# Per-head attention softmax batched over both channel halves, value-bias columns split out of the attention stage, and the rotation stage reordered with part of its eviction moved to ScalarE

A Trainium2 kernel in Tile, reviewed for correctness before it was run.

## The reference

~~~python
import numpy as np
import jax
import jax.numpy as jnp
def _softmax(x, axis=-1):
    return jax.nn.softmax(x, axis=axis)
def _gelu(x):
    return jax.nn.gelu(x, approximate=True)
def _silu(x):
    return jax.nn.silu(x)
def _sigmoid(x):
    return jax.nn.sigmoid(x)
def _layernorm(x, axis=-1, eps=1e-5):
    m = jnp.mean(x, axis=axis, keepdims=True)
    v = jnp.var(x, axis=axis, keepdims=True)
    return (x - m) / jnp.sqrt(v + eps)
def _scatter_add(tgt, idx, src, axis=0):
    return tgt.at[idx].add(src)
def _segment_sum(src, seg, n):
    return jax.ops.segment_sum(src, seg, n)
kernel_name = 'mk_conv_preact_d2_conv_nchw256_c8e142'
def setup_inputs(seed: int = 0):
    np.random.seed(seed)
    _w = jnp.asarray
    def _rec_inputs():
        import jax
        import jax.numpy as jnp
        _gk = jax.random.key(seed)
        x = -0.0003482 + 1 * jax.random.normal(jax.random.fold_in(_gk, 1), (8, 256, 96, 96), jnp.float32)
        return x
    x = _rec_inputs()
    def _L0_conv_setup():
        import jax, jax.numpy as jnp
        import numpy as np
        NUM_HEADS = 8
        EPS = 1e-12
        def pconv(x, w, b=None):
            y = jnp.einsum('bchw,oc->bohw', x, w)
            if b is not None:
                y = y + b[None, :, None, None]
            return y
        def l2_normalize_lastdim(z):
            n = jnp.sqrt(jnp.sum(jnp.real(z * jnp.conj(z)), axis=-1, keepdims=True))
            return z / jnp.maximum(n, EPS)
        key = jax.random.key(seed)
        ks = jax.random.split(key, 9)
        b, c, h, w = (8, 256, 96, 96)
        scale = 0.02
        x = jax.random.normal(ks[0], (b, c, h, w), dtype=jnp.float32)
        w1 = jax.random.normal(ks[1], (c, c), dtype=jnp.float32) * scale
        b1 = jax.random.normal(ks[2], (c,), dtype=jnp.float32) * scale
        w2 = jax.random.normal(ks[3], (c, c), dtype=jnp.float32) * scale
        b2 = jax.random.normal(ks[4], (c,), dtype=jnp.float32) * scale
        w3 = jax.random.normal(ks[5], (c, c), dtype=jnp.float32) * scale
        b3 = jax.random.normal(ks[6], (c,), dtype=jnp.float32) * scale
        w_out = jax.random.normal(ks[7], (c, c), dtype=jnp.float32) * scale
        temperature = jnp.ones((NUM_HEADS, 1, 1), dtype=jnp.float32)
        return {'x': x, 'w1': w1, 'b1': b1, 'w2': w2, 'b2': b2, 'w3': w3, 'b3': b3, 'w_out': w_out, 'temperature': temperature}
    _L0_conv_all = _L0_conv_setup()
    _L0_conv_in = {k: v for k, v in _L0_conv_all.items() if k in ('w1', 'b1', 'w2', 'b2', 'w3', 'b3', 'w_out', 'temperature', )}
    del _L0_conv_all
    def _L1_conv_setup():
        import jax, jax.numpy as jnp
        import numpy as np
        EPS = 1e-06
        key = jax.random.key(seed)
        ks = jax.random.split(key, 7)
        B, C, H, W = (8, 256, 128, 128)
        ratio = 8
        d = C // ratio
        x = jax.random.normal(ks[0], (B, C, H, W), dtype=jnp.float32)
        Wq = jax.random.normal(ks[1], (d, C), dtype=jnp.float32) * 0.05
        bq = jax.random.normal(ks[2], (d,), dtype=jnp.float32) * 0.05
        Wk = jax.random.normal(ks[3], (d, C), dtype=jnp.float32) * 0.05
        bk = jax.random.normal(ks[4], (d,), dtype=jnp.float32) * 0.05
        Wv = jax.random.normal(ks[5], (C, C), dtype=jnp.float32) * 0.05
        bv = jax.random.normal(ks[6], (C,), dtype=jnp.float32) * 0.05
        return {'x': x, 'Wq': Wq, 'bq': bq, 'Wk': Wk, 'bk': bk, 'Wv': Wv, 'bv': bv}
    _L1_conv_all = _L1_conv_setup()
    _L1_conv_in = {k: v for k, v in _L1_conv_all.items() if k in ('Wq', 'bq', 'Wk', 'bk', 'Wv', 'bv', )}
    del _L1_conv_all
    return {
        "x": x,
        "L0_conv_w1": _L0_conv_in["w1"],
        "L0_conv_b1": _L0_conv_in["b1"],
        "L0_conv_w2": _L0_conv_in["w2"],
        "L0_conv_b2": _L0_conv_in["b2"],
        "L0_conv_w3": _L0_conv_in["w3"],
        "L0_conv_b3": _L0_conv_in["b3"],
        "L0_conv_w_out": _L0_conv_in["w_out"],
        "L0_conv_temperature": _L0_conv_in["temperature"],
        "L1_conv_Wq": _L1_conv_in["Wq"],
        "L1_conv_bq": _L1_conv_in["bq"],
        "L1_conv_Wk": _L1_conv_in["Wk"],
        "L1_conv_bk": _L1_conv_in["bk"],
        "L1_conv_Wv": _L1_conv_in["Wv"],
        "L1_conv_bv": _L1_conv_in["bv"],
    }
def reference(x, L0_conv_w1, L0_conv_b1, L0_conv_w2, L0_conv_b2, L0_conv_w3, L0_conv_b3, L0_conv_w_out, L0_conv_temperature, L1_conv_Wq, L1_conv_bq, L1_conv_Wk, L1_conv_bk, L1_conv_Wv, L1_conv_bv):
    import jax
    import jax.numpy as jnp
    def _L0_conv_ref(x, w1, b1, w2, b2, w3, b3, w_out, temperature):
        import jax, jax.numpy as jnp
        import numpy as np
        NUM_HEADS = 8
        EPS = 1e-12
        def pconv(x, w, b=None):
            y = jnp.einsum('bchw,oc->bohw', x, w)
            if b is not None:
                y = y + b[None, :, None, None]
            return y
        def l2_normalize_lastdim(z):
            n = jnp.sqrt(jnp.sum(jnp.real(z * jnp.conj(z)), axis=-1, keepdims=True))
            return z / jnp.maximum(n, EPS)
        b, c, h, w = x.shape
        head = NUM_HEADS
        cp = c // head
        hw = h * w
        q_f = jnp.fft.fft2(pconv(x, w1, b1), axes=(-2, -1))
        k_f = jnp.fft.fft2(pconv(x, w2, b2), axes=(-2, -1))
        v_f = jnp.fft.fft2(pconv(x, w3, b3), axes=(-2, -1))
        q_f = q_f.reshape(b, head, cp, hw)
        k_f = k_f.reshape(b, head, cp, hw)
        v_f = v_f.reshape(b, head, cp, hw)
        q_f = l2_normalize_lastdim(q_f)
        k_f = l2_normalize_lastdim(k_f)
        attn = jnp.einsum('bhcn,bhdn->bhcd', q_f, k_f) * temperature[None].astype(q_f.dtype)
        attn = jax.lax.complex(jax.nn.softmax(jnp.real(attn), axis=-1), jax.nn.softmax(jnp.imag(attn), axis=-1))
        out = jnp.einsum('bhcd,bhdn->bhcn', attn, v_f)
        out = jnp.abs(jnp.fft.ifft2(out, axes=(-2, -1)))
        out = out.reshape(b, c, h, w)
        return pconv(out, w_out)
    def _L1_conv_ref(x, Wq, bq, Wk, bk, Wv, bv):
        import jax, jax.numpy as jnp
        import numpy as np
        EPS = 1e-06
        B, C, H, W = x.shape
        N = H * W
        xf = x.reshape(B, C, N)
        q = jax.nn.softplus(jnp.einsum('dc,bcn->bnd', Wq, xf) + bq)
        k = jax.nn.softplus(jnp.einsum('dc,bcn->bdn', Wk, xf) + bk[None, :, None])
        v = jnp.einsum('ec,bcn->ben', Wv, xf) + bv[None, :, None]
        attn_map = jnp.einsum('bdn,ben->bde', k, v)
        k_sum = jnp.sum(k, axis=-1) + EPS
        norm = 1.0 / jnp.einsum('bnd,bd->bn', q, k_sum)
        out = jnp.einsum('bnd,bde,bn->ben', q, attn_map, norm)
        return out.reshape(B, C, H, W)
    def _gn(v, G=32, eps=1e-5):
        B_, C_, H_, W_ = v.shape
        g = v.reshape(B_, G, C_ // G, H_, W_)
        m = jnp.mean(g, axis=(2, 3, 4), keepdims=True)
        s = jnp.var(g, axis=(2, 3, 4), keepdims=True)
        return ((g - m) / jnp.sqrt(s + eps)).reshape(v.shape)
    def _ln_c(v, eps=1e-6):
        m = jnp.mean(v, axis=1, keepdims=True)
        s = jnp.var(v, axis=1, keepdims=True)
        return (v - m) / jnp.sqrt(s + eps)
    def _ln_t(v, eps=1e-5):
        m = jnp.mean(v, axis=-1, keepdims=True)
        s = jnp.var(v, axis=-1, keepdims=True)
        return (v - m) / jnp.sqrt(s + eps)
    def _to_tokens(v):
        B_, C_, H_, W_ = v.shape
        return v.reshape(B_, C_, H_ * W_).transpose(0, 2, 1)
    def _from_tokens(t, like):
        B_, C_, H_, W_ = like.shape
        return t.transpose(0, 2, 1).reshape(B_, C_, H_, W_)
    x = x + _L0_conv_ref(_gn(x), L0_conv_w1, L0_conv_b1, L0_conv_w2, L0_conv_b2, L0_conv_w3, L0_conv_b3, L0_conv_w_out, L0_conv_temperature)
    x = x + _L1_conv_ref(_gn(x), L1_conv_Wq, L1_conv_bq, L1_conv_Wk, L1_conv_bk, L1_conv_Wv, L1_conv_bv)
    return x
~~~

## The kernel before

This version passed the check below.

Parts that the change does not touch are left out, as marked.

~~~python
from contextlib import ExitStack
from math import pi, sin
import concourse.bass as bass
import concourse.tile as tile
from concourse import mybir
from concourse.masks import make_identity
from concourse._compat import with_exitstack
F32 = mybir.dt.float32
AF = mybir.ActivationFunctionType
ALU = mybir.AluOpType
AX = mybir.AxisListType
P = 128
KC = 2
HEAD = 32
D = 32
ROWS = 8
TR = 6
T0 = 4
NZ = 33
NH = 8
GN_EPS = 1e-5
NORM_EPS = 1e-12
KSUM_EPS = 1e-6
@with_exitstack
def two_layer_kernel(ctx: ExitStack, tc: tile.TileContext, x, w1t, b1, w2t, b2, w3, b3, wot, temp,
                     wqt, bq, wkt, bk, wvt, bv, gavg, gmat, tmat, out):
    nc = tc.nc
    B, C, H, W = x.shape
    HW = H * W
    NT = H // ROWS
    TW = ROWS * W
    CH = 384
    PR = CH // W
    NC = HW // CH
    NB = 4
    NS = NC // NB
    assert C == KC * P and H == W and TW == 2 * CH and NT == 2 * NS and NC == 2 * NT and W <= P and H % TR == 0
    const = ctx.enter_context(tc.tile_pool(name="const", bufs=1))
    one = ctx.enter_context(tc.tile_pool(name="one", bufs=1))
    two = ctx.enter_context(tc.tile_pool(name="two", bufs=2))
    three = ctx.enter_context(tc.tile_pool(name="three", bufs=3))
    ring = ctx.enter_context(tc.tile_pool(name="ring", bufs=4))
    psum = ctx.enter_context(tc.tile_pool(name="psum", bufs=5, space=bass.MemoryType.PSUM))
    dram = ctx.enter_context(tc.tile_pool(name="dram", bufs=1, space=bass.MemoryType.DRAM))
    pacc = ctx.enter_context(tc.tile_pool(name="pacc", bufs=3, space=bass.MemoryType.PSUM))
    x_v = x.rearrange("b (k p) h w -> b p k (h w)", p=P)
    out_v = out.rearrange("b (k p) h w -> b p k (h w)", p=P)
    arenas = [const.tile([P, KC, HW], F32, name=f"arena{i}") for i in range(2)]
# ... lines 49 to 66 left out
    def acc_tile(name):
        return pacc.tile([P, 512], F32, tag="acc", name=name)
    def ring_tile(name):
        return ring.tile([P, 6 * C], F32, tag="ring", name=name)
    def ps_tile(name):
        return psum.tile([P, 512], F32, tag="ps", name=name)
# ... lines 73 to 87 left out
    ident = const.tile([P, P], F32, name="ident")
    make_identity(nc, ident)
    ones = const.tile([P, P], F32, name="ones")
    nc.vector.memset(ones, 1.0)
    mask4 = const.tile([P, D + 4], F32, name="mask4")
    nc.vector.memset(mask4, 0.0)
    gsel = const.tile([P, NZ, 4], F32, name="gsel")
    nc.vector.memset(gsel, 0.0)
    esel = const.tile([P, 4], F32, name="esel")
# ... lines 97 to 102 left out
    rep4 = const.tile([P, P], F32, name="rep4")
    sel8 = const.tile([P, 8 * D], F32, name="sel8")
    NX = 6
    xT = const.tile([P, NX, 2, C + 2], F32, name="xT")
# ... lines 107 to 110 left out
    at = const.tile([P, KC, NZ + 3, NH], F32, name="at")
    nc.vector.memset(at, 0.0)
    gavg_sb = const.tile([P, P], F32, name="gavg_sb")
# ... lines 114 to 116 left out
    pw = const.tile([P, 4], F32, name="pw")
# ... lines 118 to 128 left out
    hw2 = const.tile([P, 1], F32, name="hw2")
# ... lines 130 to 132 left out
    epsb = const.tile([P, 1], F32, name="epsb")
    nc.vector.memset(epsb, GN_EPS)
    wo = const.tile([P, KC, C], F32, name="wo")
    wo_v = wot.rearrange("(n q) o -> q n o", q=HEAD)
    wkq0 = const.tile([P, KC, 2, D], F32, name="wkq0")
    for c, v in enumerate((wkt, wqt)):
        nc.scalar.dma_start(out=wkq0[:, :, c, :], in_=v.rearrange("(k p) o -> p k o", p=P))
    b12 = const.tile([P, 2, P], F32, name="b12")
    b3col = const.tile([P, KC], F32, name="b3col")
    bkq4 = const.tile([P, 2], F32, name="bkq4")
    tcol = const.tile([P, KC], F32, name="tcol")
# ... lines 144 to 160 left out
    csn = const.tile([P, 3, H], F32, name="csn")
    N = H // 2
# ... lines 163 to 168 left out
    rt = dram.tile([H, 2 * W], F32, name="rt")
    rb = dram.tile([H, 2 * W], F32, name="rb")
    rx = dram.tile([H // TR, W, TR, W + 1], F32, name="rx")
    xtd = dram.tile([2, (H // 2 - PR * T0 + 1) * W, C], F32, name="xtd")
    def tables():
# ... lines 174 to 196 left out
        load_small()
    def window(h, n, back):
        v = (rb if back else rt)[h:h + n, 0 if back else 1:]
        return bass.AP(v.tensor, v.offset, [[1, W], [2 * W, n], [1, W]])
# ... lines 201 to 205 left out
    def new_stats(name):
        return two.tile([P, KC, NC, 6], F32, tag="st", name=name)
    def channels(st, name):
        mv = two.tile([P, KC, 2], F32, tag="mv", name=f"mv_{name}")
# ... lines 210 to 212 left out
    def group_norm(mv, name):
# ... lines 214 to 218 left out
        dm = two.tile([P, KC], F32, tag="dm", name=f"dm_{name}")
        nc.vector.tensor_sub(dm, mv[:, :, 0], pm[:, 0:KC])
        dv = two.tile([P, KC], F32, tag="dv", name=f"dv_{name}")
        nc.scalar.activation(dv, dm, AF.Square)
        nmean = two.tile([P, KC], F32, tag="nmean", name=f"nmean_{name}")
# ... lines 224 to 226 left out
        sd = two.tile([P, KC], F32, tag="sd", name=f"sd_{name}")
        nc.scalar.activation(sd, pv[:, 0:KC], AF.Sqrt, bias=epsb)
        rstd = two.tile([P, KC], F32, tag="rstd", name=f"rstd_{name}")
# ... lines 230 to 235 left out
    def pair_sums(b):
# ... lines 237 to 247 left out
        w0 = one.tile([P, KC, H + 1], F32, tag="ys", name=f"w0_{b}")
# ... lines 249 to 263 left out
        back = three.tile([P, TR * (W + 1)], F32, tag="tm", name=f"back_{b}")[:, 0:2 * C].rearrange(
# ... lines 265 to 293 left out
        for i, (t, j) in enumerate(steps):
            front, both = ahead
            pt = ps_tile(f"eoT_{b}_{t}_{j}").rearrange("p (c n) -> p c n", c=2)
            for k in range(KC):
                nc.tensor.transpose(pt[:, 0, k * P:(k + 1) * P], front[:, k], ident)
                nc.tensor.transpose(pt[:, 1, k * P:(k + 1) * P], back[:, i % 2, k], ident)
            nc.scalar.activation(both, pt, AF.Copy, scale=pw[:, j:j + 1])
            evicted[0] = both
            if b and t >= T0:
                for c in range(2):
                    nc.sync.dma_start(out=turned(c, PR * t, 1 + P * j)[0:P], in_=both[:, c])
            eo = sum_slot()[:, :, 0:C]
            if i + 1 < len(steps):
                ahead = turn_back(i + 1)
            pool = (j if t < 5 else i < 13) if b and i < len(steps) - 5 else None
            for c, (op, on_pool) in enumerate(((ALU.add, nc.gpsimd.tensor_add), (ALU.subtract, nc.gpsimd.tensor_sub))):
                if pool or pool is None and c:
                    on_pool(eo[:, c], both[:, 0], both[:, 1])
                else:
                    nc.vector.scalar_tensor_tensor(eo[:, c], in0=pt[:, 0], scalar=pw[:, j:j + 1], in1=both[:, 1],
                                                   op0=ALU.mult, op1=op)
            if pending is not None:
                products(*pending, first, False)
                first = False
            pending = (eo, P)
            if j in (1, 2):
                stats_chunk(st0, b, 2 * (NT - 1 - t) + j - 1)
            if (t, j) == (0, 1):
                wl = ring_tile(f"wl_{b}").rearrange("p (k o) -> p k o", k=KC)
                for o, v in enumerate((w1t, w2t, w3)):
                    nc.sync.dma_start(out=wl[:, :, o * C:(o + 1) * C], in_=v.rearrange("(k p) o -> p k o", p=P))
            if b and (t, j) == (T0, 2):
                n = H // 2 - PR * T0
                pt = ps_tile(f"w0T_{b}")
                col = xts[-2][:, 0, 0]
                for k in range(KC):
                    nc.tensor.transpose(pt[0:H + 1 - PR * T0, k * P:(k + 1) * P], w0[:, k, PR * T0:H + 1], ident)
                nc.scalar.copy(col[0:H + 1 - PR * T0], pt[0:H + 1 - PR * T0, 0:C])
                for c in range(2):
                    o = c * (H // 2 + 1)
                    nc.sync.dma_start(out=xtd[c].rearrange("(h w) n -> h w n", w=W)[0:n, 0], in_=col[o:o + n])
            yield
        s0[b] = channels(st0, f"a{b}"), acc, products, pending, wl
    y0 = {}
    m0 = {}
    def attention(b):
        mv, acc, products, pending, wl = s0.pop(b)
        w12, w3n = wl[:, :, 0:2 * C], wl[:, :, 2 * C:3 * C]
        products(*pending, False, True)
        nmean, rstd, dm = yield from group_norm(mv, f"a{b}")
        scr = [ring_tile(f"scr{i}_{b}") for i in range(3)]
        dmm = two.tile([P, KC, 2], F32, tag="dmm", name=f"dmm_{b}")
        for c, v in enumerate((dm, mv[:, :, 0])):
            nc.vector.tensor_mul(dmm[:, :, c], v, rstd)
        CW = 3 * P
        odd = scr[2][:, 4 * C:4 * C + CW]
        nc.scalar.copy(odd, acc[1][:, 0:CW])
        cov = scr[2][:, 0:4 * C].rearrange("p (c n) -> p c n", c=2)
        nc.vector.tensor_add(cov[:, 0, 0:CW], acc[0][:, 0:CW], odd)
        nc.vector.tensor_sub(cov[:, 1, 0:CW], acc[0][:, 0:CW], odd)
        yield 4
        pb = ps_tile(f"qkm_{b}")
        for k in range(KC):
            for m in range(KC):
                nc.tensor.matmul(pb[32 * m:32 * m + 2, 0:2 * P], lhsT=dmm[:, k, :],
                                 rhs=w12[:, k, :].rearrange("p (c n) -> p c n", c=2)[:, :, m * P:(m + 1) * P],
                                 start=(k == 0), stop=(k == KC - 1), skip_group_check=True)
        yield 1
        qkm = [scr[1][32 * m:32 * m + 2, 0:6 * P].rearrange("p (i c n) -> p i c n", i=3, c=2) for m in range(KC)]
        for m in range(KC):
            nc.vector.tensor_add(qkm[m][:, 0], b12[32 * m:32 * m + 2],
                                 pb[32 * m:32 * m + 2, 0:2 * P].rearrange("p (c n) -> p c n", c=2))
            nc.vector.tensor_scalar_mul(qkm[m][:, 1], qkm[m][:, 0], hw2[32 * m:32 * m + 2])
            nc.vector.tensor_mul(qkm[m][:, 2], qkm[m][:, 0], qkm[m][:, 1])
        pt = ps_tile(f"covT_{b}")
        nc.tensor.transpose(pt[:, 0:P], cov[:, 1, P:2 * P], ident)
        nc.scalar.copy(cov[:, 1, CW:CW + P], pt[:, 0:P])
        nc.vector.tensor_scalar_mul(cov[:, 0, 0:P], cov[:, 0, 0:P], rstd[:, 0:1])
        nc.vector.tensor_scalar(cov[:, 0, P:2 * P], cov[:, 0, P:2 * P], scalar1=rstd[:, 0:1], scalar2=2.0,
# ... lines 373 to 376 left out
        def block(c, k, m):
            i = (0, 1, 3, 2)[2 * k + m] * P
            return cov[:, c, i:i + P]
        yield 2
        prod = scr[0][:, 0:4 * C].rearrange("p (k n) -> p k n", k=KC)
        for m in range(KC):
            pv = ps_tile(f"cw_{b}_{m}")
            for k in range(m + 1):
                nc.tensor.matmul(pv, lhsT=block(0, k, m), rhs=w12[:, k, :], start=(k == 0), stop=(k == m))
            nc.vector.scalar_tensor_tensor(prod[:, m, :], in0=pv, scalar=rstd[:, m:m + 1], in1=w12[:, m, :],
                                           op0=ALU.mult, op1=ALU.mult)
            r = slice(32 * m, 32 * m + 2)
            part = prod[r, 0, :].rearrange("p (c n) -> p c n", c=2)[:, :, m * P:(m + 1) * P]
            nc.vector.tensor_add(part, part, qkm[m][:, 2])
            yield 1
        pu = ps_tile(f"cw2_{b}")
        for m in range(KC):
            for k in range(KC):
                nc.tensor.matmul(pu[:, m * C:(m + 1) * C], lhsT=block(1, k, m), rhs=w12[:, k, C:2 * C],
                                 start=(k == 0), stop=(k == KC - 1))
        cw2 = scr[2][:, 4 * C:6 * C].rearrange("p (k n) -> p k n", k=KC)
        for m in range(KC):
            nc.scalar.activation(cw2[:, m, :], pu[:, m * C:(m + 1) * C], AF.Copy, scale=rstd[:, m:m + 1])
        yield 2
        lg = [acc_tile(f"lg{m}_{b}")[:, 0:P] for m in range(KC)]
        for m in range(KC):
            r = slice(m * P, (m + 1) * P)
            for k in range(KC):
                nc.tensor.matmul(lg[m], lhsT=w12[:, k, r], rhs=cw2[:, k, r], start=(k == 0), stop=False)
            nc.tensor.matmul(lg[m], lhsT=qkm[m][:, 1, 0], rhs=qkm[m][:, 0, 1], start=False, stop=True)
            yield 1
        pk = ps_tile(f"ssk_{b}")
        for k in range(KC):
            nc.tensor.matmul(pk[:, 0:C], lhsT=ones, rhs=prod[:, k, C:2 * C], start=(k == 0), stop=(k == KC - 1))
        rk = scr[0][:, 4 * C:5 * C]
        nc.scalar.activation(rk, pk[:, 0:C], AF.Sqrt, scale=0.5 * HW)
        nc.vector.tensor_scalar_max(rk, rk, NORM_EPS)
        nc.vector.reciprocal(rk, rk)
        yield 1
        pq = ps_tile(f"ssq_{b}")
        for m in range(KC):
            r = slice(m * P, (m + 1) * P)
            for k in range(KC):
                nc.tensor.matmul(pq[:, m:m + 1], lhsT=prod[:, k, r], rhs=ones[:, 0:1], start=(k == 0), stop=(k == KC - 1))
        rq = one.tile([P, KC], F32, tag="rq", name=f"rq_{b}")
        nc.scalar.activation(rq, pq[:, 0:KC], AF.Sqrt, scale=0.5 * HW)
        nc.vector.tensor_scalar_max(rq, rq, NORM_EPS)
        nc.vector.reciprocal(rq, rq)
        nc.vector.scalar_tensor_tensor(rq, in0=rq, scalar=0.5 * HW, in1=tcol, op0=ALU.mult, op1=ALU.mult)
        yield 4
        for m in range(KC):
            l = two.tile([P, HEAD], F32, tag="l", name=f"l_{b}_{m}")
            for j in range(4):
                s = slice(32 * j, 32 * j + 32)
                nc.vector.tensor_mul(l[s, :], lg[m][s, s], rk[s, m * P + 32 * j:m * P + 32 * j + 32])
            nc.vector.tensor_scalar_mul(l, l, rq[:, m:m + 1])
            nmax = two.tile([P, 1], F32, tag="nmax", name=f"nmax_{b}_{m}")
            nc.vector.reduce_max(nmax, l, axis=AX.X, negate=True)
            ssum = two.tile([P, 1], F32, tag="ssum", name=f"ssum_{b}_{m}")
            nc.scalar.activation(l, l, AF.Exp, bias=nmax, accum_out=ssum)
            nc.vector.reciprocal(ssum, ssum)
            sbd = scr[0][:, 5 * C + m * P:5 * C + (m + 1) * P]
            nc.gpsimd.memset(sbd, 0.0)
            for j in range(4):
                s = slice(32 * j, 32 * j + 32)
                nc.vector.tensor_scalar_mul(sbd[s, s], l[s, :], ssum[s, :])
            yield (8, 4)[m]
            pa = ps_tile(f"at_{b}_{m}")
            nc.tensor.matmul(pa[:, 0:4 * NZ], lhsT=sbd, rhs=gsel.rearrange("p n h -> p (n h)"), start=True, stop=True)
            nc.vector.tensor_copy(at[:, m, 0:NZ, 4 * m:4 * m + 4], pa[:, 0:4 * NZ].rearrange("p (n h) -> p n h", h=4))
            nc.vector.tensor_add(at[:, m, 16, 4 * m:4 * m + 4], esel, pa[:, 64:68])
        yield 1
        pg = ps_tile(f"b3_{b}")
        atf = at.rearrange("p m n h -> p m (n h)")
        for c in range(3):
            for j, r in enumerate(blocks(c)):
                for k in range(KC):
                    nc.tensor.matmul(pg[r, c:c + 1], lhsT=columns(atf, k, c, j), rhs=b3col[:, k:k + 1],
                                     start=(c == 0 and k == 0), stop=(k == KC - 1), skip_group_check=True)
        beta = one.tile([P, 3], F32, tag="beta", name=f"beta_{b}")
        nc.vector.tensor_copy(beta, pg[:, 0:3])
        yield 1
        MZ = (NZ + 3) * NH
        mz = one.tile([P, KC, MZ], F32, tag="wbig", name=f"mz_{b}")
        nc.gpsimd.memset(mz[:, :, NZ * NH:MZ], 0.0)
        for k in range(KC):
            pm = ps_tile(f"mz_{b}_{k}")
            for m in range(KC):
                nc.tensor.matmul(pm[:, 0:NZ * NH], lhsT=w3n[:, m, k * P:(k + 1) * P],
                                 rhs=at[:, m, 0:NZ].rearrange("p n h -> p (n h)"), start=(m == 0), stop=(m == KC - 1))
            nc.vector.tensor_scalar_mul(mz[:, k, 0:NZ * NH], pm[:, 0:NZ * NH], rstd[:, k:k + 1])
            yield 1
        m0[b] = mz, nmean, beta
    def columns(t, k, c, j):
        return t[:, k, c * P:(c + 1) * P] if c < 2 else t[:, k, 2 * P:2 * P + 32]
    def blocks(c):
        return [slice(0, P)] if c < 2 else [slice(32 * j, 32 * j + 32) for j in range(4)]
    def rotate(b):
        y = image(y_of(b))
        ys = one.tile([P, KC, H + 1], F32, tag="ys", name=f"ys_{b}")
        def spilled(h):
            return b > 0 and PR * T0 <= h < H - PR * T0 and h != H // 2
        def load_r(h):
            tm = three.tile([P, TR * (W + 1)], F32, tag="tm", name=f"tm_{b}_{h}")[0:W].rearrange("p (r w) -> p r w", r=TR)
            turned = H // 2 <= h < H - PR * T0
            if b > turned:
                nc.sync.dma_start(out=tm, in_=rx[h // TR])
                return tm
            lo = 0
            while lo < TR:
                back = h + lo > H // 2 and spilled(h + lo)
                hi = lo + 2
                while hi < TR and back == (h + hi > H // 2 and spilled(h + hi)):
                    hi += 2
                nc.sync.dma_start(out=tm[:, lo:hi, 0:W], in_=window(h + lo, hi - lo, back))
                lo = hi
            nc.gpsimd.tensor_copy(tm[:, :, W:W + 1], csn[0:W, 2, h:h + TR].unsqueeze(2))
            if b == turned:
                nc.sync.dma_start(out=rx[h // TR], in_=tm)
            return tm
        pieces = [TR * i for i in (15, 14, 3, 4, 0, 5, 6, 8, 7, 9, 1, 10, 11, 13, 12, 2)]
        order = [h + r for h in pieces for r in range(0, TR, 2)]
        xts = {}
        def fetch(i):
            if i < len(order) and spilled(order[i]):
                xts[i] = xT[:, i % NX]
                h = order[i]
                c = h > H // 2
                rows = turned(c, H - h - 1 if c else h, 0)[0:2 * W]
                nc.sync.dma_start(out=xts[i][0:W, :, 0:C], in_=rows.rearrange("(r w) n -> w r n", w=W))
        def step(h, due, xt=None):
            if h is not None:
                pt = ps_tile(f"xr_{b}_{h}")
            if due is not None:
                g, gt, tm = due
                back = g > H // 2 and spilled(g)
                pu = ps_tile(f"y_{b}_{g}")
            for r in range(2):
                for k in range(KC):
                    if h is not None and h + r:
                        o = x_col(h + r)
                        nc.tensor.transpose(pt[0:W, r * C + k * P:r * C + (k + 1) * P], x_of(b)[:, k, o:o + W], ident)
                    if due is not None and g + r:
                        o = (r * KC + k) * (W + 1)
                        nc.tensor.matmul(pu[:, o:o + W + 1], lhsT=gt[0:W, 1 - r if back else r, k * P:(k + 1) * P], rhs=tm[:, g % TR + r, :],
                                         start=True, stop=True)
            if due is not None:
                src = pu[:, 0:2 * KC * (W + 1)].rearrange("p (r k w) -> p k w r", r=2, k=KC)
                r = 0 if g else 1
                nc.vector.tensor_copy(ys[:, :, g + r:g + 2], src[:, :, W, r:2])
                nc.vector.tensor_copy(y[:, :, :, g + r:g + 2], src[:, :, 0:W, r:2] if back else src[:, :, W - 1::-1, r:2])
            if h is not None:
                r = 0 if h else 1
                nc.scalar.copy(xt[0:W, r:2, 0:C], pt[0:W, r * C:2 * C].rearrange("p (r n) -> p r n", n=C))
        tms = [load_r(g) for g in pieces[0:3]]
        pieces = pieces[3:]
        pending = []
        for i, h in enumerate(order):
            if i % (TR // 2) == 0:
                tm = tms.pop(0)
            if i % (TR // 2) == 2 and i > 2 and pieces:
                tms.append(load_r(pieces.pop(0)))
            if i == len(order) - TR:
                o = x_col(0)
                nc.gpsimd.tensor_copy(y[:, :, :, 0], x_of(b)[:, :, o:o + W])
                nc.gpsimd.memset(ys[:, :, 0:1], 0.0)
            if not spilled(h):
                xts[i] = xT[:, i % NX]
            step(None if spilled(h) else h, pending.pop(0) if len(pending) == 2 else None, xts[i])
            pending.append((h, xts.pop(i), tm))
            fetch(i + 3)
            yield
        for p in pending:
            step(None, p)
        y0[b] = ys
    st1s, kxt = {}, {}
    def images(b):
        mz, nmean, beta = m0.pop(b)
        ys = y0.pop(b)
        x, y = x_of(b), y_of(b)
        nc.vector.tensor_copy(ys[:, :, H:H + 1], nmean.unsqueeze(2))
        pg = ps_tile(f"zs_{b}")
        for c in range(3):
            for j, r in enumerate(blocks(c)):
                for k in range(KC):
                    mm = nc.tensor.matmul(pg[r, c * (H + 1):(c + 1) * (H + 1)], lhsT=columns(mz, k, c, j), rhs=ys[:, k, :],
                                          start=(c == 0 and k == 0), stop=(k == KC - 1), skip_group_check=True)
                    if c or k:
                        tc.keep_in_program_order(mm)
        nc.vector.tensor_add(beta.unsqueeze(2), beta.unsqueeze(2),
                             pg[:, 0:3 * (H + 1)].rearrange("p (c h) -> p c h", c=3)[:, :, H:H + 1])
        sg = [xT[:, 1, 1, 0:H], xT[:, 1, 1, H:2 * H], xT[:, 2, 0, 0:H]]
        for c in range(3):
            nc.vector.scalar_tensor_tensor(sg[c], in0=csn[:, 1, :], scalar=beta[:, c:c + 1],
                                           in1=pg[:, c * (H + 1):c * (H + 1) + H], op0=ALU.mult, op1=ALU.add)
        tab = [xT[:, 0, c, 0:2 * H].rearrange("p (t h) -> p t h", t=2) for c in range(2)]
        tab16 = xT[:, 1, 0, 0:H]
        for i, (c, o, op) in enumerate(((0, 1, ALU.add), (0, 1, ALU.subtract), (1, 0, ALU.subtract), (1, 0, ALU.add))):
            nc.vector.scalar_tensor_tensor(tab[i // 2][:, i % 2, :], in0=csn[:, 0, :], scalar=beta[:, c:c + 1], in1=sg[o],
                                           op0=ALU.mult, op1=op)
        nc.vector.tensor_scalar_mul(tab16, csn[:, 0, :], beta[:, 2:3])
        nc.vector.tensor_mul(sg[2], sg[2], sg[2])
        kxt[b] = [three.tile([P, TR * (W + 1)], F32, tag="tm", name=f"xt{i}_{b}")[:, 0:2 * (C + 2)].rearrange(
            "p (j n) -> p j n", j=2) for i in range(2)]
        for t in (*kxt[b], *(xT[:, i] for i in range(4))):
            nc.gpsimd.memset(t[:, :, C:C + 2], 1.0)
        st1 = new_stats(f"st1_{b}")
        def x_chunk(i):
            return 2 * (NT - 1 - i) if i < NT else 2 * (i - NT) + 1
        def apply(out, k, c, j, i):
            o = 0
            for h, n in chunk_rows(x_chunk(i)):
                mm = nc.tensor.matmul(out[:, o:o + n * W], lhsT=columns(mz, k, c, j), rhs=y[:, k, h * W:(h + n) * W],
                                      start=(k == 0 and o == 0), stop=(k == KC - 1), skip_group_check=True)
                if o and k == 0:
                    tc.keep_in_program_order(mm)
                o += n * W
        def project(i, e):
            c = x_chunk(i)
            n = slice(c * CH, (c + 1) * CH)
            for m in range(KC):
                po = acc_tile(f"po_{b}_{i}_{m}")
                for k in range(KC):
                    nc.tensor.matmul(po[:, 0:CH], lhsT=wo[:, k, m * P:(m + 1) * P], rhs=e[:, k, :],
                                     start=(k == 0), stop=(k == KC - 1))
                nc.vector.tensor_add(x[:, m, n], x[:, m, n], po[:, 0:CH])
            stats_chunk(st1, b, c)
        pending = []
        for i in range(NC):
            if i % 8 == 0:
                v16 = []
                p16 = [ps_tile(f"z16_{b}_{i + t}") for t in (0, 4)]
                for t in range(2):
                    for k in range(KC):
                        for j, r in enumerate(blocks(2)):
                            apply(p16[t][r], k, 2, j, i + 4 * t + j)
                for t in range(2):
                    v = two.tile([P, CH], F32, tag="v16", name=f"v16_{b}_{i + 4 * t}")
                    v3 = v.rearrange("p (q h) -> p q h", h=H)
                    nc.vector.tensor_add(v3, p16[t][:, 0:CH].rearrange("p (q h) -> p q h", h=H),
                                         tab16.unsqueeze(1).to_broadcast([P, PR, H]))
                    nc.scalar.activation(v, v, AF.Square)
                    nc.gpsimd.tensor_add(v3, v3, sg[2].unsqueeze(1).to_broadcast([P, PR, H]))
                    v16.append(v)
            if b + 1 < B and i % 2 and 3 <= i <= NT + 1:
                load_x(b + 1, NT - 1 - (i - 3) // 2)
            e = ring_tile(f"e_{b}_{i}").rearrange("p (t n) -> p t n", t=4)
            for c in range(2):
# ... lines 625 to 627 left out
                nc.vector.tensor_add(
                    e[:, 2 * c:2 * c + 2, :].rearrange("p t (q h) -> p t q h", h=H),
                    pz[:, 0:CH].rearrange("p (q h) -> p q h", h=H).unsqueeze(1).to_broadcast([P, 2, PR, H]),
                    tab[c].unsqueeze(2).to_broadcast([P, 2, PR, H]))
            nc.scalar.activation(e, e, AF.Square)
            nc.gpsimd.tensor_add(e[:, 0:2, :], e[:, 0:2, :], e[:, 2:4, :])
            nc.scalar.activation(e[:, 0:2, :], e[:, 0:2, :], AF.Sqrt)
            nc.scalar.activation(e[0:NH, 1, :], v16[i % 8 // 4][32 * (i % 4):32 * (i % 4) + NH, :], AF.Sqrt)
            pending.append((i, e))
            if len(pending) > 2:
                project(*pending.pop(0))
        for p in pending:
            yield 1.5
            project(*p)
        st1s[b] = st1
    l1 = {}
    def layer1(b):
        st1 = st1s.pop(b)
        own = ring_tile(f"own_{b}")
        bvs = own[:, C + 4:2 * C + 4]
        nc.sync.dma_start(out=bvs, in_=bv.partition_broadcast(P))
        nmean, rstd, _ = yield from group_norm(channels(st1, f"b{b}"), f"b{b}")
        wkq = one.tile([P, KC, 2, D], F32, tag="wkq", name=f"wkq_{b}")
        wvs = one.tile([P, KC, C], F32, tag="wbig", name=f"wvs_{b}")
# ... lines 652 to 660 left out
        bkqs = one.tile([P, 2], F32, tag="bkqs", name=f"bkqs_{b}")
# ... lines 662 to 696 left out
        def softplus(c, s):
            n = slice(s * CH, (s + 1) * CH)
            z, e = kq(c, s), ex[:, c, n]
            u = two.tile([P, CH], F32, tag="v16", name=f"spu_{b}_{c}_{s}")
# ... lines 701 to 705 left out
        kx = acc_tile(f"kx_{b}")
        def add_kx(i, xt, kT):
            for j in range(NB):
                nc.tensor.matmul(kx[32 * j:32 * j + 32, 0:C + 1], lhsT=kT[:, 32 * j:32 * j + 32],
# ... lines 710 to 715 left out
        for s in range(NS):
# ... lines 717 to 722 left out
            for i in range(s * CH // P, (s + 1) * CH // P):
# ... lines 724 to 742 left out
                yield 0.25
            if b + 1 < B and s >= NS // 2:
                load_x(b + 1, NT // 2 - 1 - (s - NS // 2))
        for p in pend:
# ... lines 747 to 750 left out
        nc.vector.tensor_copy(kxs, kx[:, 0:C + 1])
        yield 0.5
        pt = ps_tile(f"kxT_{b}")
        nc.tensor.matmul(pt[:, C:C + 1], lhsT=rep4, rhs=kxs[:, C:C + 1], start=True, stop=True)
        for k in range(KC):
            nc.tensor.matmul(pt[:, k * P:(k + 1) * P], lhsT=kxs[:, k * P:(k + 1) * P], rhs=rep4, start=True, stop=True)
        ksum = one.tile([P, 1], F32, tag="ksum", name=f"ksum_{b}")
        nc.vector.tensor_copy(ksum, pt[:, C:C + 1])
        kse = one.tile([P, 1], F32, tag="kse", name=f"kse_{b}")
# ... lines 760 to 762 left out
        kxT = own[:, 2 * C + 4:3 * C + 4].rearrange("p (k n) -> p k n", k=KC)
        nc.scalar.copy(kxT.rearrange("p k n -> p (k n)"), pt[:, 0:C])
        yield 0.5
        pd = ps_tile(f"den_{b}")
        for t in range(2):
            for g in range(4):
                nc.tensor.matmul(pd[32 * g:32 * g + 32, 0:CH], lhsT=kse4[:, 4 - 4 * t:4 - 4 * t + 32],
                                 rhs=kq(1, 4 * t + g if 4 * t + g < NS else g), start=(t == 0), stop=(t == 1))
        rec = two.tile([P, CH], F32, tag="v16", name=f"rec_{b}")
        nc.vector.reciprocal(rec, pd[:, 0:CH])
        pa = ps_tile(f"am_{b}")
        for k in range(KC):
            nc.tensor.matmul(pa[:, 0:C], lhsT=kxT[:, k, :], rhs=wvs[:, k, :], start=(k == 0), stop=(k == KC - 1))
        am = own[:, 3 * C + 4:4 * C + 4]
        nc.vector.scalar_tensor_tensor(am, in0=bvs, scalar=ksum, in1=pa[:, 0:C], op0=ALU.mult, op1=ALU.add)
        yield 2
        l1[b] = x, kq, rec, am
    def output(b, x, kq, rec, am):
        def select(s, pd):
            t, g = divmod(s, 4)
            nc.tensor.matmul(pd[:, 0:CH], lhsT=sel8[32 * g:32 * g + 32, t * P:(t + 1) * P], rhs=rec[32 * g:32 * g + 32],
                             start=True, stop=True)
            return pd
        alone = b + 1 == B
        def qn(s):
            return kq(1, s) if alone or s < 2 else xT[:, s - 2].rearrange("p c n -> p (c n)")[:, 0:CH]
        def normalize(s, pd):
            nc.vector.tensor_mul(qn(s), kq(1, s), pd[:, 0:CH])
        if alone:
            pds = [select(s, (acc_tile if s else ps_tile)(f"rec_{b}_{s}")) for s in range(4)]
            normalize(0, pds[0])
        else:
            for ss in (range(4), range(4, NS)):
                pds = [select(s, ps_tile(f"rec_{b}_{s}")) for s in ss]
                for s, pd in zip(ss, pds):
                    normalize(s, pd)
                if ss[0] == 0:
                    yield 1
            load_x(b + 1, 0)
        for s in range(NS):
            for m in range(KC):
                po = []
                for j in range(NB):
                    ps = ps_tile(f"o_{b}_{s}_{m}_{j}")
                    jj = slice(32 * j, 32 * j + 32)
                    nc.tensor.matmul(ps[:, 0:CH], lhsT=am[jj, m * P:(m + 1) * P], rhs=qn(s)[jj], start=True, stop=True)
                    po.append(ps)
                for j in range(NB):
                    r = slice((NB * s + j) * CH, (NB * s + j + 1) * CH)
                    if j < NB - 1:
                        nc.vector.tensor_add(x[:, m, r], x[:, m, r], po[j][:, 0:CH])
                    else:
                        t = two.tile([P, CH], F32, tag="v16", name=f"po_{b}_{s}_{m}_{j}")
                        nc.scalar.copy(t, po[j][:, 0:CH])
                        nc.gpsimd.tensor_add(x[:, m, r], x[:, m, r], t)
                if alone and m == 0 and s + 1 < NS:
                    if s + 1 >= 4:
                        pds.append(select(s + 1, acc_tile(f"rec_{b}_{s + 1}")))
                    normalize(s + 1, pds[s + 1])
                if b + 1 < B and m and s == 1:
                    load_x(b + 1, 1)
                yield 1
            for j in range(NB):
                for h, n_ in chunk_rows(NB * s + j):
                    nc.sync.dma_start(out=out_v[b, :, :, h * W:(h + n_) * W], in_=x[:, :, x_col(h):x_col(h) + n_ * W])
    def weave(stage, other):
        due = 0
        for n in stage:
            due += n
            while due >= 1:
                next(other, None)
                due -= 1
    def finish(stage):
        for _ in stage:
            pass
    sums = pair_sums(0)
    with tc.manual_schedule(engines={mybir.EngineType.DVE, mybir.EngineType.Pool}):
        for _ in range(NT):
            next(sums)
        tables()
        finish(sums)
    turns = rotate(0)
    for b in range(B):
        with tc.manual_schedule(engines={mybir.EngineType.PE, mybir.EngineType.Pool}):
            weave(attention(b), turns)
            finish(turns)
        sums = pair_sums(b + 1) if b + 1 < B else iter(())
        weave(images(b), sums)
        weave(layer1(b), sums)
        with tc.manual_schedule(engines={mybir.EngineType.PE, mybir.EngineType.DVE, mybir.EngineType.Pool, mybir.EngineType.SP,
                                         mybir.EngineType.Activation}):
            weave(output(b, *l1.pop(b)), sums)
            if b + 1 < B:
                turns = rotate(b + 1)
                finish(sums)
_OUT = ((8, 256, 96, 96), 'float32')
def kernel(x, L0_conv_w1, L0_conv_b1, L0_conv_w2, L0_conv_b2, L0_conv_w3, L0_conv_b3, L0_conv_w_out,
           L0_conv_temperature, L1_conv_Wq, L1_conv_bq, L1_conv_Wk, L1_conv_bk, L1_conv_Wv, L1_conv_bv):
    import numpy as _np
    import concourse.bacc as _bacc
    import concourse.tile as _tile
    from concourse import mybir as _mybir
    from concourse.bass_utils import run_bass_kernel_spmd as _run
    def t(a):
        return _np.ascontiguousarray(_np.asarray(a).T)
# ... lines 868 to 870 left out
    a = 2 * _np.pi * (_np.outer(_np.arange(32), _np.arange(32)) % 32) / 32
    gmat = _np.concatenate([_np.kron(_np.eye(4), f(a) / 32) for f in (_np.cos, _np.sin)], axis=1)
    gmat = gmat.astype(_np.float32)
    a = 2 * _np.pi * _np.arange(9216) / 9216
    n = _np.arange(96)
    t_ = _np.arange(9216)
    ph = a[(n[:, None] * t_[None, :]) % 9216]
    dre, dim = _np.cos(ph).mean(0), _np.sin(ph).mean(0)
    ti = (96 * (n[None, None, :] - n[:, None, None]) + n[None, :, None]) % 9216
    tmat = _np.concatenate([-dim[ti], dre[ti], dim[ti]], axis=2).astype(_np.float32)
    ins = [
        ("x", x), ("w1t", t(L0_conv_w1)), ("b1", L0_conv_b1), ("w2t", t(L0_conv_w2)), ("b2", L0_conv_b2),
# ... lines 883 to 885 left out
    ]
    nc = _bacc.Bacc("TRN2", target_bir_lowering=False, num_devices=1)
    arrays, args = {}, []
    for name, a in ins:
        a = _np.ascontiguousarray(a)
        arrays[f"in_{name}_dram"] = a
        args.append(nc.dram_tensor(f"in_{name}_dram", a.shape, _mybir.dt.from_np(a.dtype),
                                   kind="ExternalInput").ap())
    shape, dtype = _OUT
    args.append(nc.dram_tensor("out_0_dram", shape, _mybir.dt.from_np(_np.dtype(dtype)),
# ... lines 896 to 901 left out
~~~

## The change

The change shortens the serial chain in `attention`. Logits of both channel halves go into one PSUM bank, and the scaling, max, reciprocal and block-diagonal fill then run once over a `[P, KC, HEAD]` tile instead of once per half. The bias product, which only `images` needs, moves to `b3_part` after the rotation so that `mz` is ready sooner. `rotate` takes its row pieces in a new order that mixes spilled and unspilled pieces, and on odd trips with only spilled work ScalarE evicts the rotated rows in place of VectorE.

~~~diff
--- before.py
+++ after.py
@@ -397,14 +397,16 @@
         cw2 = scr[2][:, 4 * C:6 * C].rearrange("p (k n) -> p k n", k=KC)
         for m in range(KC):
             nc.scalar.activation(cw2[:, m, :], pu[:, m * C:(m + 1) * C], AF.Copy, scale=rstd[:, m:m + 1])
         yield 2
-        lg = [acc_tile(f"lg{m}_{b}")[:, 0:P] for m in range(KC)]
+        lgs = acc_tile(f"lg_{b}")[:, 0:C].rearrange("p (m n) -> p m n", m=KC)
         for m in range(KC):
             r = slice(m * P, (m + 1) * P)
             for k in range(KC):
-                nc.tensor.matmul(lg[m], lhsT=w12[:, k, r], rhs=cw2[:, k, r], start=(k == 0), stop=False)
-            nc.tensor.matmul(lg[m], lhsT=qkm[m][:, 1, 0], rhs=qkm[m][:, 0, 1], start=False, stop=True)
+                nc.tensor.matmul(lgs[:, m], lhsT=w12[:, k, r], rhs=cw2[:, k, r], start=(m == 0 and k == 0), stop=False,
+                                 skip_group_check=True)
+            nc.tensor.matmul(lgs[:, m], lhsT=qkm[m][:, 1, 0], rhs=qkm[m][:, 0, 1], start=False, stop=True,
+                             skip_group_check=True)
             yield 1
         pk = ps_tile(f"ssk_{b}")
         for k in range(KC):
             nc.tensor.matmul(pk[:, 0:C], lhsT=ones, rhs=prod[:, k, C:2 * C], start=(k == 0), stop=(k == KC - 1))
@@ -422,31 +424,47 @@
         nc.scalar.activation(rq, pq[:, 0:KC], AF.Sqrt, scale=0.5 * HW)
         nc.vector.tensor_scalar_max(rq, rq, NORM_EPS)
         nc.vector.reciprocal(rq, rq)
         nc.vector.scalar_tensor_tensor(rq, in0=rq, scalar=0.5 * HW, in1=tcol, op0=ALU.mult, op1=ALU.mult)
-        yield 4
+        yield 3
+        ls = two.tile([P, KC, HEAD], F32, tag="l", name=f"l_{b}")
+        rk3 = rk.rearrange("p (m n) -> p m n", m=KC)
+        for j in range(4):
+            s = slice(32 * j, 32 * j + 32)
+            nc.vector.tensor_mul(ls[s], lgs[s, :, s], rk3[s, :, s])
+        nc.vector.tensor_mul(ls, ls, rq.unsqueeze(2).to_broadcast([P, KC, HEAD]))
+        nmax = two.tile([P, KC], F32, tag="nmax", name=f"nmax_{b}")
+        nc.vector.reduce_max(nmax, ls, axis=AX.X, negate=True)
+        ssum = two.tile([P, KC], F32, tag="ssum", name=f"ssum_{b}")
         for m in range(KC):
-            l = two.tile([P, HEAD], F32, tag="l", name=f"l_{b}_{m}")
-            for j in range(4):
-                s = slice(32 * j, 32 * j + 32)
-                nc.vector.tensor_mul(l[s, :], lg[m][s, s], rk[s, m * P + 32 * j:m * P + 32 * j + 32])
-            nc.vector.tensor_scalar_mul(l, l, rq[:, m:m + 1])
-            nmax = two.tile([P, 1], F32, tag="nmax", name=f"nmax_{b}_{m}")
-            nc.vector.reduce_max(nmax, l, axis=AX.X, negate=True)
-            ssum = two.tile([P, 1], F32, tag="ssum", name=f"ssum_{b}_{m}")
-            nc.scalar.activation(l, l, AF.Exp, bias=nmax, accum_out=ssum)
-            nc.vector.reciprocal(ssum, ssum)
-            sbd = scr[0][:, 5 * C + m * P:5 * C + (m + 1) * P]
-            nc.gpsimd.memset(sbd, 0.0)
-            for j in range(4):
-                s = slice(32 * j, 32 * j + 32)
-                nc.vector.tensor_scalar_mul(sbd[s, s], l[s, :], ssum[s, :])
-            yield (8, 4)[m]
-            pa = ps_tile(f"at_{b}_{m}")
-            nc.tensor.matmul(pa[:, 0:4 * NZ], lhsT=sbd, rhs=gsel.rearrange("p n h -> p (n h)"), start=True, stop=True)
-            nc.vector.tensor_copy(at[:, m, 0:NZ, 4 * m:4 * m + 4], pa[:, 0:4 * NZ].rearrange("p (n h) -> p n h", h=4))
-            nc.vector.tensor_add(at[:, m, 16, 4 * m:4 * m + 4], esel, pa[:, 64:68])
-        yield 1
+            nc.scalar.activation(ls[:, m], ls[:, m], AF.Exp, bias=nmax[:, m:m + 1], accum_out=ssum[:, m:m + 1])
+        nc.vector.reciprocal(ssum, ssum)
+        sbd = scr[0][:, 5 * C:6 * C].rearrange("p (m n) -> p m n", m=KC)
+        nc.gpsimd.memset(sbd, 0.0)
+        for j in range(4):
+            s = slice(32 * j, 32 * j + 32)
+            nc.vector.tensor_mul(sbd[s, :, s], ls[s], ssum[s].unsqueeze(2).to_broadcast([HEAD, KC, HEAD]))
+        yield 9
+        pa = ps_tile(f"at_{b}").rearrange("p (m n) -> p m n", m=KC)
+        for m in range(KC):
+            nc.tensor.matmul(pa[:, m, 0:4 * NZ], lhsT=sbd[:, m], rhs=gsel.rearrange("p n h -> p (n h)"), start=(m == 0), stop=True,
+                             skip_group_check=True)
+        for m in range(KC):
+            nc.vector.tensor_copy(at[:, m, 0:NZ, 4 * m:4 * m + 4], pa[:, m, 0:4 * NZ].rearrange("p (n h) -> p n h", h=4))
+            nc.vector.tensor_add(at[:, m, 16, 4 * m:4 * m + 4], esel, pa[:, m, 64:68])
+        yield 3
+        MZ = (NZ + 3) * NH
+        mz = one.tile([P, KC, MZ], F32, tag="wbig", name=f"mz_{b}")
+        nc.gpsimd.memset(mz[:, :, NZ * NH:MZ], 0.0)
+        for k in range(KC):
+            pm = ps_tile(f"mz_{b}_{k}")
+            for m in range(KC):
+                nc.tensor.matmul(pm[:, 0:NZ * NH], lhsT=w3n[:, m, k * P:(k + 1) * P],
+                                 rhs=at[:, m, 0:NZ].rearrange("p n h -> p (n h)"), start=(m == 0), stop=(m == KC - 1))
+            nc.vector.tensor_scalar_mul(mz[:, k, 0:NZ * NH], pm[:, 0:NZ * NH], rstd[:, k:k + 1])
+            yield 1
+        m0[b] = mz, nmean
+    def b3_part(b):
         pg = ps_tile(f"b3_{b}")
         atf = at.rearrange("p m n h -> p m (n h)")
         for c in range(3):
             for j, r in enumerate(blocks(c)):
@@ -454,20 +472,9 @@
                     nc.tensor.matmul(pg[r, c:c + 1], lhsT=columns(atf, k, c, j), rhs=b3col[:, k:k + 1],
                                      start=(c == 0 and k == 0), stop=(k == KC - 1), skip_group_check=True)
         beta = one.tile([P, 3], F32, tag="beta", name=f"beta_{b}")
         nc.vector.tensor_copy(beta, pg[:, 0:3])
-        yield 1
-        MZ = (NZ + 3) * NH
-        mz = one.tile([P, KC, MZ], F32, tag="wbig", name=f"mz_{b}")
-        nc.gpsimd.memset(mz[:, :, NZ * NH:MZ], 0.0)
-        for k in range(KC):
-            pm = ps_tile(f"mz_{b}_{k}")
-            for m in range(KC):
-                nc.tensor.matmul(pm[:, 0:NZ * NH], lhsT=w3n[:, m, k * P:(k + 1) * P],
-                                 rhs=at[:, m, 0:NZ].rearrange("p n h -> p (n h)"), start=(m == 0), stop=(m == KC - 1))
-            nc.vector.tensor_scalar_mul(mz[:, k, 0:NZ * NH], pm[:, 0:NZ * NH], rstd[:, k:k + 1])
-            yield 1
-        m0[b] = mz, nmean, beta
+        m0[b] += beta,
     def columns(t, k, c, j):
         return t[:, k, c * P:(c + 1) * P] if c < 2 else t[:, k, 2 * P:2 * P + 32]
     def blocks(c):
         return [slice(0, P)] if c < 2 else [slice(32 * j, 32 * j + 32) for j in range(4)]
@@ -493,9 +500,9 @@
             nc.gpsimd.tensor_copy(tm[:, :, W:W + 1], csn[0:W, 2, h:h + TR].unsqueeze(2))
             if b == turned:
                 nc.sync.dma_start(out=rx[h // TR], in_=tm)
             return tm
-        pieces = [TR * i for i in (15, 14, 3, 4, 0, 5, 6, 8, 7, 9, 1, 10, 11, 13, 12, 2)]
+        pieces = [TR * i for i in (15, 14, 3, 4, 0, 5, 6, 1, 7, 8, 13, 9, 10, 2, 11, 12)]
         order = [h + r for h in pieces for r in range(0, TR, 2)]
         xts = {}
         def fetch(i):
             if i < len(order) and spilled(order[i]):
@@ -503,9 +510,9 @@
                 h = order[i]
                 c = h > H // 2
                 rows = turned(c, H - h - 1 if c else h, 0)[0:2 * W]
                 nc.sync.dma_start(out=xts[i][0:W, :, 0:C], in_=rows.rearrange("(r w) n -> w r n", w=W))
-        def step(h, due, xt=None):
+        def step(h, due, xt=None, on_scalar=False):
             if h is not None:
                 pt = ps_tile(f"xr_{b}_{h}")
             if due is not None:
                 g, gt, tm = due
@@ -523,9 +530,10 @@
             if due is not None:
                 src = pu[:, 0:2 * KC * (W + 1)].rearrange("p (r k w) -> p k w r", r=2, k=KC)
                 r = 0 if g else 1
                 nc.vector.tensor_copy(ys[:, :, g + r:g + 2], src[:, :, W, r:2])
-                nc.vector.tensor_copy(y[:, :, :, g + r:g + 2], src[:, :, 0:W, r:2] if back else src[:, :, W - 1::-1, r:2])
+                (nc.scalar.copy if on_scalar else nc.vector.tensor_copy)(
+                    y[:, :, :, g + r:g + 2], src[:, :, 0:W, r:2] if back else src[:, :, W - 1::-1, r:2])
             if h is not None:
                 r = 0 if h else 1
                 nc.scalar.copy(xt[0:W, r:2, 0:C], pt[0:W, r * C:2 * C].rearrange("p (r n) -> p r n", n=C))
         tms = [load_r(g) for g in pieces[0:3]]
@@ -541,9 +549,10 @@
                 nc.gpsimd.tensor_copy(y[:, :, :, 0], x_of(b)[:, :, o:o + W])
                 nc.gpsimd.memset(ys[:, :, 0:1], 0.0)
             if not spilled(h):
                 xts[i] = xT[:, i % NX]
-            step(None if spilled(h) else h, pending.pop(0) if len(pending) == 2 else None, xts[i])
+            due = pending.pop(0) if len(pending) == 2 else None
+            step(None if spilled(h) else h, due, xts[i], due is not None and spilled(due[0]) and spilled(h) and i % 2)
             pending.append((h, xts.pop(i), tm))
             fetch(i + 3)
             yield
         for p in pending:
@@ -845,8 +854,9 @@
     for b in range(B):
         with tc.manual_schedule(engines={mybir.EngineType.PE, mybir.EngineType.Pool}):
             weave(attention(b), turns)
             finish(turns)
+            b3_part(b)
         sums = pair_sums(b + 1) if b + 1 < B else iter(())
         weave(images(b), sums)
         weave(layer1(b), sums)
         with tc.manual_schedule(engines={mybir.EngineType.PE, mybir.EngineType.DVE, mybir.EngineType.Pool, mybir.EngineType.SP,
~~~

## The check

The check is the build for the chip, then a run in the instruction-level simulator with its race detector on. The run must end, and the outputs must be finite and agree with the reference within bounds. The ways it can end:

A. it passes
B. a data race: two accesses to the same memory (SBUF, PSUM or DRAM) that nothing orders, a PSUM bank conflict among them
C. a semaphore race: a wait that different increments can meet, or an increment or clear that is not ordered with a wait and can change what the wait sees
D. deadlock or hang: instructions wait on each other for ever, whether the build finds the cycle, the simulator stops, or the run times out
E. NaN or inf turns up in an output or on the way
F. wrong values: finite, but they differ from the reference by more than the check allows
G. a read of memory that was never written or still holds another tile's data, or an access out of bounds
H. the build refuses the kernel: no space, an operand or instruction that the hardware rules do not allow, or a check of the builder such as low-precision accumulation
I. the chip stops the program with an error

## The review, before the run

**Logit bank.** `lgs` is one `acc` tile, a whole 2 KiB bank, with halves at columns 0–127 and 128–255. Only `start=(m == 0 and k == 0)` clears. The Trainium skill's PSUM page says such a matmul clears the written-bits of the whole bank on the quadrants it writes, here all four. The first matmul of `m=1` therefore overwrites, and its two successors add. The idiom needs PE order, and `attention` runs under `manual_schedule` with PE listed. The two K=2 matmuls on row groups 0 and 32 are separated by two K=128 matmuls. The logits now need one `acc` slot fewer.

**`pa` bank.** Each half writes 132 columns, at 0 and at 256 of 512. `start=(m == 0)` clears, and `m=1` finds clear bits. Reads cover only `0:4 * NZ` and `64:68` of each half, all written. The bias matmuls already relied on the same pattern.

**Softmax indices.**
- `lgs[s, :, s]` and `rk3[s, :, s]` are [32, 2, 32], and `rk3[s, m, s]` is the old `rk[s, m*P+32j : …+32]`.
- `rq.unsqueeze(2)` broadcasts along the head axis.
- `reduce_max` over X gives [P, 2].
- Each Exp uses its own bias and accumulator column.
- `sbd` occupies `5 * C:6 * C` of `scr[0]`, clear of `prod` (0:4C) and `rk` (4C:5C). The Pool memset precedes the block writes on the same tile, so Tile orders them.
- Every two-SBUF-input multiply starts both inputs in the same quadrant.

**Split of the bias.** `weave` exhausts `attention`, so `m0[b]` holds `(mz, nmean)` before `b3_part` runs. `m0[b] += beta,` appends a one-tuple, and `images` unpacks three. `b3_part` is still inside the manual block, so its single clearing matmul goes first. `at` is const and is next written in the following batch, which Tile orders after these reads. `mz` reads `at` and not `beta`, so the swap is legal.

**Piece order.** The new tuple holds each of 0–15 once.
- The first two pieces give h = 84–94, all unspilled, so trips 0–2 need no fetch.
- `fetch(i + 3)` writes slot `(i + 3) % 6`, last held by trip i−3, whose `due` ran at trip i−1.
- `tm` has three slots. Trip 5 loads the fourth piece after piece 0's last use at trip 4.
- `rx` is filled by piece index in batch 0 or 1 and read later, so order within a batch is immaterial.
- Pieces 8 and 13, which mix spilled and unspilled rows, still split their windows in `load_r`.

**ScalarE eviction.** `on_scalar` needs both rows spilled, so g is never 0 and `h` arrives as None. The pattern has three free dimensions with the same reversal as before. VectorE still reads column W of the same bank for `ys`. Tile serialises same-bank accesses of two engines within a tensor. The unchanged `kxT` tile in `layer1` already has VectorE and ScalarE readers with no data link between them. The destination columns of `y` are disjoint.

**Deadlock.** PE and Pool follow code order, and every new dependency points forward in code. The smaller yields only leave more rotation steps to `finish(turns)`.

**Least trusted place.** SBUF space. `l` grows from 128 to 256 bytes in two buffers, and the remaining growth is a few bytes. The visible tiles sum to about 212,000 of about 212,800 bytes per partition: arenas 147,456, ring 24,576, `xT` 12,384, `tm` about 7,000, and the rest about 20,500. That leaves under a kilobyte unpadded and about a hundred bytes if small tiles are padded to 32. Some tiles may sit in lines left out, but the extra 256 bytes appear to fit.

Numerics are the same products in the same order, and `scalar.copy` moves fp32 values unchanged.

Chances: A 83%, B 3%, C 1%, D 3%, E 1%, F 2%, G 1%, H 5%, I 1%.

Forecast: A

## The result

The version failed with a data race.

~~~text
PsumBankConflict: PSUM bank conflict (core 0): PE WRITE(lg_0_1161) and the earlier PE WRITE(lg_0_1161) both use PSUM bank 6, partitions 0-31, and nothing orders them: the earlier instruction is PE instruction #418 and engine PE is only synchronized with PE instructions through #406. PSUM collision: two Tensor Engine matmuls from different row tiles (stationary operands at SBUF partitions 0 and 32, tiling mode 32x128) write the same PSUM bank quadrant (partitions 0-127 and 0-127) without ordering. The PE array runs different row tiles of one tiling mode concurrently; on trn2 this is NRT error 1004 (PSUM_COLLISION) at 4 or more fp32 columns per matmul and silently wrong sums at 1-2 columns. Order the two with a semaphore wait, or put them on different banks. (neuron-cc's scheduler fences such pairs, in a pass concourse does not run; Tile serializes the accesses to each PSUM bank.)
Prior Instruction I-1164 :  PE Matmult out=[dt.float32@lg_0_1161_set:[[512, 128], [1, 128]]] in=[dt.float32@scr1_0_965_set+128:[[1536, 2], [1, 128]], dt.float32@scr1_0_965_set+256:[[1536, 2], [1, 128]]] start_tensor_calc=False stop_tensor_calc=True tile_size=(32, 128) tile_position=(0, 0) 
Current Instruction I-1182 :  PE Matmult out=[dt.float32@lg_0_1161_set+128:[[512, 128], [1, 128]]] in=[dt.float32@scr1_0_965_set+49280:[[1536, 2], [1, 128]], dt.float32@scr1_0_965_set+49408:[[1536, 2], [1, 128]]] start_tensor_calc=False stop_tensor_calc=True tile_size=(32, 128) tile_position=(32, 0) 
~~~

## The repair

A later version passed the same check. Against the failing version:

~~~diff
--- before.py
+++ after.py
@@ -392,26 +392,24 @@
         pu = ps_tile(f"cw2_{b}")
         for m in range(KC):
             for k in range(KC):
                 nc.tensor.matmul(pu[:, m * C:(m + 1) * C], lhsT=block(1, k, m), rhs=w12[:, k, C:2 * C],
                                  start=(k == 0), stop=(k == KC - 1))
         cw2 = scr[2][:, 4 * C:6 * C].rearrange("p (k n) -> p k n", k=KC)
         for m in range(KC):
             nc.scalar.activation(cw2[:, m, :], pu[:, m * C:(m + 1) * C], AF.Copy, scale=rstd[:, m:m + 1])
         yield 2
-        lgs = acc_tile(f"lg_{b}")[:, 0:C].rearrange("p (m n) -> p m n", m=KC)
+        lg = [acc_tile(f"lg{m}_{b}")[:, 0:P] for m in range(KC)]
         for m in range(KC):
             r = slice(m * P, (m + 1) * P)
             for k in range(KC):
-                nc.tensor.matmul(lgs[:, m], lhsT=w12[:, k, r], rhs=cw2[:, k, r], start=(m == 0 and k == 0), stop=False,
-                                 skip_group_check=True)
-            nc.tensor.matmul(lgs[:, m], lhsT=qkm[m][:, 1, 0], rhs=qkm[m][:, 0, 1], start=False, stop=True,
-                             skip_group_check=True)
+                nc.tensor.matmul(lg[m], lhsT=w12[:, k, r], rhs=cw2[:, k, r], start=(k == 0), stop=False)
+            nc.tensor.matmul(lg[m], lhsT=qkm[m][:, 1, 0], rhs=qkm[m][:, 0, 1], start=False, stop=True)
             yield 1
         pk = ps_tile(f"ssk_{b}")
         for k in range(KC):
             nc.tensor.matmul(pk[:, 0:C], lhsT=ones, rhs=prod[:, k, C:2 * C], start=(k == 0), stop=(k == KC - 1))
         rk = scr[0][:, 4 * C:5 * C]
         nc.scalar.activation(rk, pk[:, 0:C], AF.Sqrt, scale=0.5 * HW)
         nc.vector.tensor_scalar_max(rk, rk, NORM_EPS)
         nc.vector.reciprocal(rk, rk)
         yield 1
@@ -421,22 +419,22 @@
             for k in range(KC):
                 nc.tensor.matmul(pq[:, m:m + 1], lhsT=prod[:, k, r], rhs=ones[:, 0:1], start=(k == 0), stop=(k == KC - 1))
         rq = one.tile([P, KC], F32, tag="rq", name=f"rq_{b}")
         nc.scalar.activation(rq, pq[:, 0:KC], AF.Sqrt, scale=0.5 * HW)
         nc.vector.tensor_scalar_max(rq, rq, NORM_EPS)
         nc.vector.reciprocal(rq, rq)
         nc.vector.scalar_tensor_tensor(rq, in0=rq, scalar=0.5 * HW, in1=tcol, op0=ALU.mult, op1=ALU.mult)
         yield 3
         ls = two.tile([P, KC, HEAD], F32, tag="l", name=f"l_{b}")
-        rk3 = rk.rearrange("p (m n) -> p m n", m=KC)
-        for j in range(4):
-            s = slice(32 * j, 32 * j + 32)
-            nc.vector.tensor_mul(ls[s], lgs[s, :, s], rk3[s, :, s])
+        for m in range(KC):
+            for j in range(4):
+                s = slice(32 * j, 32 * j + 32)
+                nc.vector.tensor_mul(ls[s, m], lg[m][s, s], rk[s, m * P + 32 * j:m * P + 32 * j + 32])
         nc.vector.tensor_mul(ls, ls, rq.unsqueeze(2).to_broadcast([P, KC, HEAD]))
         nmax = two.tile([P, KC], F32, tag="nmax", name=f"nmax_{b}")
         nc.vector.reduce_max(nmax, ls, axis=AX.X, negate=True)
         ssum = two.tile([P, KC], F32, tag="ssum", name=f"ssum_{b}")
         for m in range(KC):
             nc.scalar.activation(ls[:, m], ls[:, m], AF.Exp, bias=nmax[:, m:m + 1], accum_out=ssum[:, m:m + 1])
         nc.vector.reciprocal(ssum, ssum)
         sbd = scr[0][:, 5 * C:6 * C].rearrange("p (m n) -> p m n", m=KC)
         nc.gpsimd.memset(sbd, 0.0)
~~~

## Why

**The pair.** The tool names two PE matmuls that write one tile, `lg_0_1161`, in bank 6. That is the tile of `lgs = acc_tile(f"lg_{b}")` in batch 0. Both come from the line `nc.tensor.matmul(lgs[:, m], lhsT=qkm[m][:, 1, 0], rhs=qkm[m][:, 0, 1], start=False, stop=True,`.

**Which trips.** `qkm` is built from `scr[1][32 * m:32 * m + 2, 0:6 * P]`, viewed as three by two blocks of 128 columns. So `[:, 0, 1]` starts at column 128 and `[:, 1, 0]` at column 256. I-1164 reads `scr1_0` at +128 and +256, which is `m=0` on partitions 0–1.

A ring tile has 6 * 256 = 1536 columns, so partition 32 starts at element 32 * 1536 = 49152. I-1182 reads +49280 and +49408, which is 49152 + 128 and 49152 + 256, so it is `m=1` on partitions 32–33. Its output is at column 128 of the same tile.

**Why they conflict.** The stationary operands have two rows each, at partitions 0 and 32. The tool gives both `tile_size=(32, 128)`, with positions (0, 0) and (32, 0). They are two row tiles of one tiling mode, and the PE array may run such tiles concurrently.

Each output covers partitions 0–127, so both write all four quadrants of bank 6. Disjoint columns do not help, because the conflict is over the bank and quadrant. When I-1182 comes, PE is synchronised with its own instructions only through #406, and I-1164 is #418.

**What does not order them.** Code order on PE is fixed here by `manual_schedule`, but the detector does not count it between row tiles. The two K=128 matmuls of `m=1` stand between the pair and write the same bank. They are not what is reported, which fits the message's limit to "different row tiles of one tiling mode". They do not count as a fence either.

**Before the change.** `lg = [acc_tile(f"lg{m}_{b}")[:, 0:P] for m in range(KC)]` gave each half its own bank, so the same two row tiles never met.

**The repair.** Restoring that line, with each half's matmuls aimed at `lg[m]`, removes the fault. This is a cure: the message itself offers "put them on different banks". Going back to `start=(k == 0)` and dropping `skip_group_check=True` follow from having one accumulation group per bank; the flags did not cause the conflict. Splitting the multiply into a loop over `m` and `j` also only follows, since one access pattern can no longer span both halves.

**Not involved.** The batched softmax, the shared `pa` bank, `b3_part`, the new piece order and the ScalarE eviction all stay in the version that passed. `pa` is safe from this conflict because both of its matmuls contract over all 128 partitions.

**Not settled.** The tool says Tile serialises the accesses to each PSUM bank, yet no wait ordered these two; the evidence does not show why. Keeping one bank with a semaphore wait between the two matmuls, or placing both `qkm` halves on the same row group, might also work (not run).

## On a chip

Possibly: the Trainium skill's PSUM page measures that two TensorE writes from different row tiles of one tiling mode into one bank and quadrant raise error 1004 at four or more fp32 columns, and here each writes 128. Nothing shown measures the case with two full-height matmuls between the pair, which may keep them apart in time, so harm from this exact order is not established.

## The review in hindsight

The review found the exact pair and then dismissed it: "The two K=2 matmuls on row groups 0 and 32 are separated by two K=128 matmuls." It assumed that intervening matmuls order the pair, with no line of code or rule to support that. No wait between them covers the first of the pair: the tool finds PE synchronised with itself only through #406.

For the written-bits of the merged bank, the review's reasoning about the single clearing matmul was sound. It did not ask what must order two row tiles that share a bank. The Trainium skill's PSUM page says that software must synchronise different row tiles writing one bank.

The code showed the hazard too. `qkm` places the halves at `32 * m`, and the removed lines gave each half its own `acc_tile`. In `output`, every 32-row slice `am[jj, m * P:(m + 1) * P]` writes a fresh `ps_tile`. In the code as printed, the change was the point at which two row tiles of one tiling mode first shared a tile's bank.

The remaining checks, from the softmax indices to the piece order and the SBUF space, agree with the repaired version passing. B received 3%.

## What to carry to other kernels

When a change packs several matmul outputs into one PSUM bank, list the start partition and row count of each stationary operand as well as the columns and start flags. Short-K operands at different 32-row groups are different row tiles, and two of them in one tiling mode writing the same quadrants of one bank need a wait or an explicit drain between them, or separate banks, even at disjoint columns. PE program order, and full-height matmuls in between, did not count as that ordering in the check. Outputs whose stationary operands span all 128 partitions, as with `pa`, shared a bank and passed.
